# A change to a kernel

A Trainium2 kernel in raw Bass for eight cores. Each change is traced through the code before it is run; then its result is given, and at the end why.

## The inputs

From the reference program:

~~~python
kernel_name = 'mk_adaln_d1_jaxref_2048_d534ad'
def setup_inputs(seed: int = 0):
    np.random.seed(seed)
    _w = jnp.asarray
    def _L0_attn_setup():
        import jax, jax.numpy as jnp
        import numpy as np
        B, S, DIM = (2, 2048, 2048)
        NUM_HEADS, HEAD_DIM, KV_PER = (16, 128, 1)
        NUM_KV = NUM_HEADS * KV_PER
        QKV_OUT = (NUM_HEADS + 2 * NUM_KV) * HEAD_DIM
        key = jax.random.key(seed)
        k1, k2, k3 = jax.random.split(key, 3)
        x = jax.random.normal(k1, (B, S, DIM), dtype=jnp.float32)
        w_qkv = jax.random.normal(k2, (DIM, QKV_OUT), dtype=jnp.float32) * DIM ** (-0.5)
        w_out = jax.random.normal(k3, (NUM_HEADS * HEAD_DIM, DIM), dtype=jnp.float32) * (NUM_HEADS * HEAD_DIM) ** (-0.5)
        return {'x': x, 'w_qkv': w_qkv, 'w_out': w_out}
    _L0_attn_in = _L0_attn_setup()
    def _L0_ffn_setup():
        import jax, jax.numpy as jnp
        import numpy as np
        BLOCK_SIZE = 128
        TOP_K = 16
        key = jax.random.key(seed)
        ks = jax.random.split(key, 6)
        B, S, D = (4, 2048, 2048)
        I, R, NB = (8192, 128, 64)
        s = lambda k, shape, fan_in: jax.random.normal(k, shape, jnp.float32) * (1.0 / np.sqrt(fan_in))
        return {'x': jax.random.normal(ks[0], (B, S, D), jnp.float32), 'gate_w': s(ks[1], (I, D), D), 'up_w': s(ks[2], (I, D), D), 'down_w': s(ks[3], (D, I), I), 'router_w1': s(ks[4], (R, D), D), 'router_w2': s(ks[5], (NB, R), R)}
    _L0_ffn_in = _L0_ffn_setup()
    _L0_c = _w((lambda *s: np.random.randn(*s).astype(np.float32) * 0.05)(8, 2048))
    _L0_wmod = _w((lambda *s: np.random.randn(*s).astype(np.float32) * 0.05)(2048, 6 * 2048) * (2048 ** -0.5))
    _d = {
        "L0_attn_x": _L0_attn_in["x"],
        "L0_attn_w_qkv": _L0_attn_in["w_qkv"],
        "L0_attn_w_out": _L0_attn_in["w_out"],
        "L0_ffn_gate_w": _L0_ffn_in["gate_w"],
        "L0_ffn_up_w": _L0_ffn_in["up_w"],
        "L0_ffn_down_w": _L0_ffn_in["down_w"],
        "L0_ffn_router_w1": _L0_ffn_in["router_w1"],
        "L0_ffn_router_w2": _L0_ffn_in["router_w2"],
        "L0_c": _L0_c,
        "L0_wmod": _L0_wmod,
    }
    _x0 = _d["L0_attn_x"]
    _d["L0_attn_x"] = jax.random.normal(jax.random.fold_in(jax.random.key(seed), 1), (8, 2048, 2048), dtype=_x0.dtype)
    del _x0
    return _d
~~~

## The kernel

This version passes the check below.

~~~python
import numpy as np
import concourse.bass as bass
import concourse.mybir as mybir
from concourse.bass_utils import run_bass_kernel_spmd
F32 = mybir.dt.float32
BF16 = mybir.dt.bfloat16
AF = mybir.ActivationFunctionType
OP = mybir.AluOpType
AX = mybir.AxisListType.X
S, D, NT, NDC, H, I, NB = 2048, 2048, 16, 16, 16, 8192, 64
EXP_BIAS = -12.0
QK_SCALE = 1.0 / 128.0 ** 0.5
NSLOT = H * 32
GRP = 8
NGRP = NB // GRP
class Chain:
    def __init__(self, e, sem):
        self.e, self.sem, self.n = e, sem, 0
    def step(self, ins):
        ins.then_inc(self.sem, 1)
        self.n += 1
    def last(self):
        if self.n:
            self.e.wait_ge(self.sem, self.n)
class Fills:
    def __init__(self):
        self.v, self.q, self.k, self.tr = {}, {}, {}, {}
        self.n = 0
        for s in range(4):
            for t in range(4):
                self.v[0, 4 * s + t] = self.take()
            self.q[0, s] = self.take()
            self.k[0, s] = self.take()
        for s in range(NSLOT):
            if self.has_tr(s):
                self.tr[self.tr_of(s)] = self.take()
            if s % 2 == 0:
                f = self.at(s)
                if f:
                    kind, a, b = f
                    {"v": self.v, "q": self.q, "k": self.k}[kind][a, b] = self.take()
        self.tr[63] = self.take()
    def take(self):
        self.n += 1
        return self.n - 1
    @staticmethod
    def has_tr(s):
        return s % 8 == 2 and s >= 10
    @staticmethod
    def tr_of(s):
        return (s - 10) // 8
    @staticmethod
    def at(s):
        h, r = divmod(s, 32)
        j = r // 2
        if h < 14:
            if j % 2 == 1:
                return "v", h // 2 + 1, (h % 2) * 8 + j // 2
            j //= 2
        elif h == 15 or j >= 8:
            return None
        return ("q" if j < 4 else "k"), h + 1, j % 4
    @staticmethod
    def piece(s):
        k = {0: 0, 2: 1, 3: 2, 4: 3, 6: 4}.get(s % 8)
        return None if k is None or 5 * (s // 8) + k >= 256 else 5 * (s // 8) + k
    def w_last(self, w):
        return (self.q if w % 2 == 0 else self.k)[w // 2, 3]
FILL = Fills()
def ffn_round(r):
    first = ((0, 0), (0, 1), (0, 2), (1, 0), (1, 1), (1, 2), (0, 3), (1, 3))
    return first[r] if r < 8 else divmod(r, 4)
BLOCK_END = {}
for _r in range(4 * NB):
    BLOCK_END[ffn_round(_r)[0]] = _r
def build_nc():
    nc = bass.Bass("TRN2", target_bir_lowering=False)
    x_hbm = nc.dram_tensor("x", [S, D], F32, kind="ExternalInput").ap()
    c_h = nc.dram_tensor("c", [1, D], F32, kind="ExternalInput").ap()
    wmod_h = nc.dram_tensor("wmod", [6 * D, D], F32, kind="ExternalInput").ap()
    wqk_h = nc.dram_tensor("wqk", [H * 2 * 128, D], F32, kind="ExternalInput").ap()
    wv_h = nc.dram_tensor("wv", [8 * 128, 2 * D], F32, kind="ExternalInput").ap()
    wout_h = nc.dram_tensor("w_out", [4 * 128, 8192], F32, kind="ExternalInput").ap()
    wgu_h = nc.dram_tensor("wgu", [I, 2 * D], F32, kind="ExternalInput").ap()
    wd_h = nc.dram_tensor("wd", [I, D], F32, kind="ExternalInput").ap()
    r1_h = nc.dram_tensor("r1T", [128, D], F32, kind="ExternalInput").ap()
    r2_h = nc.dram_tensor("r2T", [128, NB], F32, kind="ExternalInput").ap()
    y_hbm = nc.dram_tensor("y", [S, D], F32, kind="ExternalOutput").ap()
    acc_h = nc.dram_tensor("acc", [S, D], F32, kind="Internal").ap()
    vec_h = nc.dram_tensor("vec", [2, D], F32, kind="Internal").ap()
    maskT_h = nc.dram_tensor("maskT", [NB, S], BF16, kind="Internal").ap()
    def alloc(name, shape, dt):
        return nc.alloc_sbuf_tensor(name, shape, dt).ap()
    ident = alloc("ident", [128, 128], BF16)
    identf = alloc("identf", [128, 128], F32)
    r2T = alloc("r2T_sb", [128, NB], F32)
    modv = alloc("modv", [128, 96], F32)
    parts = alloc("parts", [128, 256], F32)
    ca1 = alloc("ca1", [128, 16], F32)
    cb1 = alloc("cb1", [128, 16], F32)
    gcol = alloc("gcol", [128, 32], F32)
    gtmp = alloc("gtmp", [128, 32], F32)
    bnst = alloc("bnst", [128, 24], F32)
    mv = alloc("mv", [128, 32], F32)
    lnt = alloc("lnt", [128, 8], F32)
    rstd = alloc("rstd", [128, 16], F32)
    nmr = alloc("nmr", [128, 16], F32)
    inv4 = alloc("inv4", [128, 8], F32)
    m8 = alloc("m8", [128, 8], F32)
    R1 = alloc("R1", [128, 32768], BF16)
    R2 = alloc("R2", [128, 32768], BF16)
    M = alloc("M", [128, 37952], BF16)
    PS = nc.alloc_psum_tensor("PS", [128, 4096], F32).ap()
    def bank(i):
        return PS[:, 512 * i:512 * (i + 1)]
    def bankb(i):
        return bank(i).bitcast(BF16)
    def mb(byte, n):
        return M[:, byte // 2:byte // 2 + n]
    def mf(byte, n):
        return M[:, byte // 2:byte // 2 + 2 * n].bitcast(F32)
    hT = R1.rearrange("p (c t) -> p c t", c=16)
    combT = R2.rearrange("p (c t) -> p c t", c=16)
    h2T = combT
    x_a = [R2[:, 4096 * j:4096 * (j + 1)].bitcast(F32) for j in range(8)]
    pt = [mb(2048 * j, 1024) for j in range(2)]
    qT = [mb(4096 + 8192 * j, 2048) for j in range(2)]
    kT = [mb(8192 + 8192 * j, 2048) for j in range(2)]
    vv = [mb(20480 + 8256 * j, 4128).rearrange("p (t h j) -> p t h j", t=16, h=2) for j in range(2)]
    cst = [mb(36992 + 1024 * j, 512) for j in range(2)]
    wqk = [mb(39040 + 4096 * j, 2048).rearrange("p (c j) -> p c j", c=16) for j in range(3)]
    wv = [mb(51328 + 8192 * j, 4096).rearrange("p (c j) -> p c j", c=16) for j in range(2)]
    wm = [mb(67712 + 1024 * j, 512) for j in range(4)]
    silu_rep = mb(71808, 2048)
    wm_p = [mb(4096 + 4096 * j, 2048) for j in range(8)]
    c_rep = x_a[7]
    xs = [mf(b, 2048) for b in (51328, 59520, 4096, 20480, 12288)]
    ga_rep = mf(39040, 2048)
    lo = [mb(47232 + 1024 * j, 512) for j in range(4)]
    f32b = [mf(2048 * j, 512) for j in range(2)]
    r1f = xs[1]
    r1hi = mb(67712, 2048).rearrange("p (c j) -> p c j", c=16)
    r1lo = mb(71808, 2048).rearrange("p (c j) -> p c j", c=16)
    rr = mf(32832, 512)
    lg = mf(34880, 256)
    lz = mf(35904, 64)
    lz2 = mf(36160, 64)
    mask_tm = mb(36416, 256)
    mask_fm = mb(36928, 512)[0:64, :]
    wo = [R1[:, 8192 * j:8192 * (j + 1)].rearrange("p (c j) -> p c j", c=16) for j in range(4)]
    gu = [R1[:, 4096 * j:4096 * (j + 1)].rearrange("p (a c j) -> p a c j", a=2, c=16) for j in range(3)]
    hid = R1[:, 16384:32768].rearrange("p (b t) -> p b t", b=GRP)
    mrep = [mb(39040 + 1024 * j, 512) for j in range(8)]
    sil = [mb(28736 + 1024 * j, 512) for j in range(2)]
    um = [mb(30784 + 1024 * j, 512) for j in range(2)]
    wd = [mb(b + 4096 * j, 2048) for b in (4096, 51328) for j in range(4)]
    ys = [mf(20480, 2048), R1[:, 12288:16384].bitcast(F32), mf(67712, 2048)]
    gb_rep = [mf(0, 1024), mf(47232, 1024)]
    def sem(name):
        return nc.alloc_semaphore(name)
    s_gi, s_mk4 = sem("gp_init"), sem("mask_part")
    s_con, s_one, s_c, s_r2 = sem("con"), sem("ones"), sem("c_in"), sem("r2_in")
    s_dv = sem("dve_step")
    s_silu = sem("silu_c")
    s_wmp = [sem(f"wmp_in{j}") for j in range(8)]
    s_wm = [sem(f"wm_in{j}") for j in range(4)]
    s_mod, s_ca1, s_stt = sem("mod"), sem("ca1"), sem("mod_piece")
    s_xa = [sem(f"x_in{j}") for j in range(8)]
    s_var, s_rt, s_ln, s_xh = sem("ln_var"), sem("ln_root"), sem("ln_stat"), sem("xhat")
    s_t, s_ta, s_td = sem("x_tr"), sem("x_ev_act"), sem("x_ev_dve")
    s_wqk = [sem(f"wqk_in{j}") for j in range(3)]
    s_wv = [sem(f"wv_in{j}") for j in range(2)]
    s_u, s_ue = sem("fill_mm"), sem("fill_ev")
    s_s, s_exp, s_pv, s_cst = sem("s_mm"), sem("exp"), sem("pv_mm"), sem("norm")
    s_gc, s_vec, s_ga, s_gb = sem("gate_cols"), sem("vec_out"), sem("ga_in"), sem("gb_in")
    s_cb1 = sem("cb1")
    s_wo = [sem(f"wo_in{j}") for j in range(4)]
    s_r1, s_r1s = sem("r1_in"), sem("r1_split")
    s_op, s_x1 = sem("op_mm"), sem("x1")
    s_xs = [sem(f"xs_in{j}") for j in range(5)]
    s_xo = [sem(f"x1_out{j}") for j in range(5)]
    s_var2, s_rt2, s_ln2, s_xh2 = sem("ln2_var"), sem("ln2_root"), sem("ln2_stat"), sem("xhat2")
    s_t2, s_f, s_hi, s_lo = sem("h2_tr"), sem("h2_f32"), sem("h2_hi"), sem("h2_lo")
    s_z, s_rr, s_lg, s_mk = sem("rz_mm"), sem("rr"), sem("lg_mm"), sem("mask")
    s_mt, s_mf, s_mo = sem("mask_tr"), sem("mask_fm"), sem("mask_out")
    s_mr = [sem(f"mrep_in{j}") for j in range(8)]
    s_gu = [sem(f"gu_in{j}") for j in range(3)]
    s_wd = [sem(f"wd_in{j}") for j in range(8)]
    s_g, s_up, s_si, s_um, s_hid = sem("g_mm"), sem("u_mm"), sem("silu"), sem("um"), sem("hid")
    s_dn, s_y = sem("dn_mm"), sem("y_add")
    s_yi = [sem(f"y_in{j}") for j in range(3)]
    s_yo = [sem(f"y_out{j}") for j in range(3)]
    def pe_fill(e, u, kind, a, b, first, last):
        dst = bank(6 + u % 2)
        if first == 0:
            if u >= 2:
                e.wait_ge(s_ue, u - 1)
            if kind == "v":
                e.wait_ge(s_wv[a % 2], 16 * (a // 2 + 1))
            else:
                w = 2 * a + (kind == "k")
                e.wait_ge(s_wqk[w % 3], 16 * (w // 3 + 1))
        for dc in range(first, last):
            if kind == "v":
                mm = e.matmul(dst[:, 0:256], hT[:, dc, b * 128:(b + 1) * 128], wv[a % 2][:, dc, :],
                              start=(dc == 0), stop=(dc == 15))
            else:
                w = 2 * a + (kind == "k")
                mm = e.matmul(dst, wqk[w % 3][:, dc, :], hT[:, dc, b * 512:(b + 1) * 512],
                              start=(dc == 0), stop=(dc == 15))
        if last == 16:
            mm.then_inc(s_u, 1)
    def pe_head_tr(e, qi):
        u = FILL.tr[qi]
        e.wait_ge(s_ue, u - 1)
        e.wait_ge(s_cst, qi + 1)
        for st in range(4):
            mm = e.matmul(bankb(6 + u % 2)[:, st * 128:(st + 1) * 128],
                          cst[qi % 2][:, st * 128:(st + 1) * 128], ident,
                          start=(st == 0), stop=(st == 3), is_transpose=True)
        mm.then_inc(s_u, 1)
    def pe_x_tr(e, t, strip, dc):
        if t >= 4:
            e.wait_ge(s_ta if t % 2 == 0 else s_td, (t - 4) // 2 + 1)
        for k in range(4):
            i = 4 * strip + k
            if dc == 0:
                e.wait_ge(s_xh, i + 1)
            mm = e.matmul(bank(t % 4)[:, k * 128:(k + 1) * 128], x_a[i % 8][:, dc * 128:(dc + 1) * 128],
                          identf, start=(k == 0), stop=(k == 3), is_transpose=True)
        mm.then_inc(s_t, 1)
    def pe_scores(e, s):
        h, r = divmod(s, 32)
        q, g = divmod(r, 8)
        if s >= 2:
            e.wait_ge(s_exp, s - 1)
        if r == 0:
            e.wait_ge(s_ue, FILL.q[h, 3] + 1)
        if q == 0 and g % 2 == 0:
            e.wait_ge(s_ue, FILL.k[h, g // 2] + 1)
        for k in range(2):
            t = 2 * g + k
            mm = e.matmul(bank(2 * (s % 2) + k), kT[h % 2][:, t * 128:(t + 1) * 128],
                          qT[h % 2][:, q * 512:(q + 1) * 512], start=True, stop=True)
        mm.then_inc(s_s, 1)
    def pe_values(e, s):
        h, r = divmod(s, 32)
        q, g = divmod(r, 8)
        if h % 2 == 0 and q == 0:
            e.wait_ge(s_ue, FILL.v[h // 2, 2 * g + 1] + 1)
        if g == 0 and s:
            e.wait_ge(s_cst, s // 8)
        e.wait_ge(s_exp, s + 1)
        for k in range(2):
            for st in range(4):
                mm = e.matmul(bank(4 + st // 2)[:, (st % 2) * 129:(st % 2) * 129 + 129],
                              pt[s % 2][:, k * 512 + st * 128:k * 512 + (st + 1) * 128],
                              vv[(h // 2) % 2][:, 2 * g + k, h % 2, :],
                              start=(g == 0 and k == 0 and st % 2 == 0), stop=(g == 7 and k == 1),
                              skip_group_check=True)
        mm.then_inc(s_pv, 1)
    def pe_h2_tr(e, s, dc):
        t = 16 * s + dc
        if t >= 2:
            e.wait_ge(s_hi, t - 1)
        else:
            e.wait_ge(s_cst, 64)
        for k in range(4):
            i = 4 * s + k
            if dc == 0:
                e.wait_ge(s_xh2, i + 1)
            mm = e.matmul(bank(4 + t % 2)[:, k * 128:(k + 1) * 128], xs[i % 5][:, dc * 128:(dc + 1) * 128],
                          identf, start=(k == 0), stop=(k == 3), is_transpose=True)
        mm.then_inc(s_t2, 1)
        if dc >= 2:
            pe_router(e, s, dc - 2)
        if dc == 15:
            pe_router(e, s, 14)
            pe_router(e, s, 15)
    def pe_router(e, s, dc):
        t = 16 * s + dc
        if dc == 0:
            if s == 0:
                e.wait_ge(s_r1s, 8)
                e.wait_ge(s_ue, FILL.n)
            else:
                e.wait_ge(s_mf, s)
        e.wait_ge(s_hi, t + 1)
        hi_v = h2T[:, dc, s * 512:(s + 1) * 512]
        e.matmul(bank(6), r1hi[:, dc, :], hi_v, start=(dc == 0), stop=False)
        e.matmul(bank(6), r1lo[:, dc, :], hi_v, start=False, stop=False)
        e.wait_ge(s_lo, t + 1)
        e.matmul(bank(6), r1hi[:, dc, :], lo[t % 4], start=False, stop=(dc == 15)).then_inc(s_z, 1)
    def pe_logits(e, s):
        e.wait_ge(s_rr, s + 1)
        if s == 0:
            e.wait_ge(s_r2, 16)
            e.wait_ge(s_ue, FILL.n)
        else:
            e.wait_ge(s_mk, s)
        for tt in range(4):
            mm = e.matmul(bank(7)[:, tt * 64:(tt + 1) * 64], rr[:, tt * 128:(tt + 1) * 128], r2T,
                          start=True, stop=True, skip_group_check=True)
        mm.then_inc(s_lg, 1)
    def pe_mask_tr(e, s):
        e.wait_ge(s_mk, s + 1)
        for tt in range(4):
            mm = e.matmul(bankb(6)[0:64, tt * 128:(tt + 1) * 128], mask_tm[:, tt * 64:(tt + 1) * 64], ident,
                          start=(tt == 0), stop=(tt == 3), is_transpose=True)
        mm.then_inc(s_mt, 1)
    def pe(e):
        e.wait_ge(s_con, 4)
        t = 0
        for dc in range(NDC):
            for strip in range(2):
                pe_x_tr(e, t, strip, dc)
                t += 1
        u = 0
        for strip in range(4):
            if strip >= 2:
                for dc in range(NDC):
                    pe_x_tr(e, t, strip, dc)
                    t += 1
            done = (32, 32, 48, 64)[strip]
            e.wait_ge(s_ta, done // 2)
            e.wait_ge(s_td, done // 2)
            for k in range(4):
                pe_fill(e, u + k, "v", 0, 4 * strip + k, 0, 16)
            pe_fill(e, u + 4, "q", 0, strip, 0, 16)
            pe_fill(e, u + 5, "k", 0, strip, 0, 16)
            u += 6
        e.wait_ge(s_one, 2)
        pe_scores(e, 0)
        for s in range(NSLOT):
            if s + 1 < NSLOT:
                pe_scores(e, s + 1)
            if FILL.has_tr(s):
                pe_head_tr(e, FILL.tr_of(s))
            f = FILL.at(s - s % 2)
            if f:
                kind, a, b = f
                tile = {"v": FILL.v, "q": FILL.q, "k": FILL.k}[kind][a, b]
                pe_fill(e, tile, kind, a, b, 8 * (s % 2), 8 * (s % 2) + 8)
            pe_values(e, s)
        for i in range(NT):
            for n in range(4):
                k = 4 * i + n
                if k >= 4:
                    e.wait_ge(s_x1, k - 3)
                else:
                    e.wait_ge(s_exp, NSLOT)
                    e.wait_ge(s_wo[n], 16)
                if i % 4 == 0 and n == 0:
                    e.wait_ge(s_ue, FILL.tr[60 + i // 4] + 1)
                for c in range(16):
                    mm = e.matmul(bank(k % 4), combT[:, c, i * 128:(i + 1) * 128], wo[n][:, c, :],
                                  start=(c == 0), stop=(c == 15))
                mm.then_inc(s_op, 1)
                if k == 0:
                    pe_head_tr(e, 63)
                if i >= 4:
                    s = (i - 4) // 4
                    if i % 4 == 0 and n >= 2:
                        for dc in range(8 * n - 16, 8 * n - 8):
                            pe_h2_tr(e, s, dc)
                    if i % 4 == 1 and n == 0:
                        pe_logits(e, s)
                    if i % 4 == 1 and n == 3:
                        pe_mask_tr(e, s)
        for G in range(NGRP):
            for r in range(32 * G, 32 * G + 32):
                b, strip = ffn_round(r)
                if r < 2:
                    e.wait_ge(s_x1, 61 + 2 * r)
                else:
                    e.wait_ge(s_si, r - 1)
                e.wait_ge(s_gu[b % 3], 16 * (b // 3 + 1))
                e.wait_ge(s_hi, 16 * (strip + 1))
                for dc in range(16):
                    mm = e.matmul(bank(2 * (r % 2)), gu[b % 3][:, 0, dc, :],
                                  h2T[:, dc, strip * 512:(strip + 1) * 512],
                                  start=(dc == 0), stop=(dc == 15))
                mm.then_inc(s_g, 1)
                if r < 2:
                    e.wait_ge(s_x1, 62 + 2 * r)
                else:
                    e.wait_ge(s_um, r - 1)
                for dc in range(16):
                    mm = e.matmul(bank(2 * (r % 2) + 1), gu[b % 3][:, 1, dc, :],
                                  h2T[:, dc, strip * 512:(strip + 1) * 512],
                                  start=(dc == 0), stop=(dc == 15))
                mm.then_inc(s_up, 1)
                if 1 <= r <= 4:
                    for dc in range(4 * r - 4, 4 * r):
                        pe_h2_tr(e, 3, dc)
                if r == 5:
                    pe_logits(e, 3)
                if r == 6:
                    pe_mask_tr(e, 3)
            if G == 0:
                e.wait_ge(s_mf, 4)
            for i in range(NT):
                for n in range(4):
                    k = G * 64 + 4 * i + n
                    if k >= 4:
                        e.wait_ge(s_y, k - 3)
                    if i % 4 == 0 and n == 0:
                        e.wait_ge(s_hid, 32 * G + 29 + i // 4)
                    for b in range(GRP):
                        if i == 0 and n == 0:
                            e.wait_ge(s_wd[b], 16 * (G + 1))
                        mm = e.matmul(bank(4 + k % 4), hid[:, b, i * 128:(i + 1) * 128],
                                      wd[b][:, n * 512:(n + 1) * 512], start=(b == 0), stop=(b == GRP - 1))
                    mm.then_inc(s_dn, 1)
    def act_root(e, i, var, root):
        e.wait_ge(var, i + 1)
        e.activation(lnt[:, 1:2], lnt[:, 0:1], AF.Sqrt).then_inc(root, 1)
    def act_xhat(e, i):
        act_root(e, i, s_var, s_rt)
        e.wait_ge(s_ln, i + 1)
        e.activation(x_a[i % 8], x_a[i % 8], AF.Identity, scale=rstd[:, i:i + 1], bias=nmr[:, i:i + 1]
                     ).then_inc(s_xh, 1)
    def act_x_ev(e, t, strip, dc):
        e.wait_ge(s_t, t + 1)
        e.wait_ge(s_ca1, dc + 1)
        e.activation(hT[:, dc, strip * 512:(strip + 1) * 512], bank(t % 4), AF.Identity,
                     scale=ca1[:, dc:dc + 1], bias=modv[:, dc:dc + 1]).then_inc(s_ta, 1)
    def act_xhat2(e, i):
        e.wait_ge(s_ln2, i + 1)
        e.wait_ge(s_xo[i % 5], 16 * (i // 5 + 1))
        e.activation(xs[i % 5], xs[i % 5], AF.Identity, scale=rstd[:, i:i + 1], bias=nmr[:, i:i + 1]
                     ).then_inc(s_xh2, 1)
    def act_hi(e, s, dc):
        t = 16 * s + dc
        e.wait_ge(s_t2, t + 1)
        if t >= 2:
            e.wait_ge(s_lo, t - 1)
        else:
            e.wait_ge(s_cb1, 1)
        e.activation(f32b[t % 2], bank(4 + t % 2), AF.Identity, scale=cb1[:, dc:dc + 1],
                     bias=modv[:, 48 + dc:49 + dc]).then_inc(s_f, 1)
        e.activation(h2T[:, dc, s * 512:(s + 1) * 512], bank(4 + t % 2), AF.Identity,
                     scale=cb1[:, dc:dc + 1], bias=modv[:, 48 + dc:49 + dc]).then_inc(s_hi, 1)
    def act_rr(e, s):
        e.wait_ge(s_z, 16 * (s + 1))
        if s:
            e.wait_ge(s_lg, s)
        e.activation(rr, bank(6), AF.Silu).then_inc(s_rr, 1)
    def act(e):
        e.wait_ge(s_c, 16)
        e.activation(silu_rep, c_rep, AF.Silu).then_inc(s_silu, 1)
        for i in range(8):
            act_xhat(e, i)
        for dc in range(NDC):
            act_x_ev(e, 2 * dc, 0, dc)
        for i in range(8, 12):
            act_xhat(e, i)
        for dc in range(0, 8, 2):
            act_x_ev(e, 32 + dc, 2, dc)
        act_xhat(e, 12)
        for dc in range(8, 16, 2):
            act_x_ev(e, 32 + dc, 2, dc)
        for i in range(13, 16):
            act_xhat(e, i)
        for dc in range(0, 16, 2):
            act_x_ev(e, 48 + dc, 3, dc)
        for s in range(NSLOT):
            e.wait_ge(s_s, s + 1)
            if s >= 2:
                e.wait_ge(s_pv, s - 1)
            else:
                e.wait_ge(s_con, 5)
            e.activation(pt[s % 2], PS[:, 1024 * (s % 2):1024 * (s % 2) + 1024], AF.Exp,
                         bias=gtmp[:, 31:32], scale=QK_SCALE).then_inc(s_exp, 1)
        for i in range(NT):
            if i >= 4 and i % 4 == 0:
                for dc in range(16):
                    act_hi(e, i // 4 - 1, dc)
            act_root(e, i, s_var2, s_rt2)
            if i >= 4 and i % 4 == 0:
                act_rr(e, i // 4 - 1)
            act_xhat2(e, i)
        for r in range(4 * NB):
            if 2 <= r <= 5:
                for dc in range(4 * r - 8, 4 * r - 4):
                    act_hi(e, 3, dc)
            if r == 5:
                act_rr(e, 3)
            e.wait_ge(s_g, r + 1)
            if r >= 2:
                e.wait_ge(s_hid, r - 1)
            e.activation(sil[r % 2], bank(2 * (r % 2)), AF.Silu).then_inc(s_si, 1)
    def dve_var(e, c, i, done):
        c.last()
        c.step(e.bn_aggr(mv[:, 2 * i:2 * i + 2], bnst))
        c.last()
        e.tensor_scalar(lnt[:, 0:1], mv[:, 2 * i + 1:2 * i + 2], 1e-5, None, OP.add).then_inc(done, 1)
    def dve_rstd(e, c, i, var, root, done):
        ve, sd, r0, a, b = (lnt[:, j:j + 1] for j in range(5))
        e.wait_ge(root, i + 1)
        c.step(e.reciprocal(r0, sd))
        c.last()
        e.wait_ge(var, i + 1)
        c.step(e.scalar_tensor_tensor(a, r0, r0, ve, OP.mult, OP.mult))
        c.last()
        c.step(e.tensor_scalar(b, a, -0.5, 1.5, OP.mult, OP.add))
        c.last()
        c.step(e.tensor_mul(rstd[:, i:i + 1], r0, b))
        c.last()
        e.scalar_tensor_tensor(nmr[:, i:i + 1], mv[:, 2 * i:2 * i + 1], -1.0, rstd[:, i:i + 1],
                               OP.mult, OP.mult).then_inc(done, 1)
    def dve_stat(e, c, i):
        xt = x_a[i % 8]
        e.wait_ge(s_xa[i % 8], 16 * (i // 8 + 1))
        if i:
            e.wait_ge(s_ln, i)
        for q in range(4):
            c.step(e.bn_stats(bnst[:, 6 * q:6 * q + 6], xt[:, 512 * q:512 * (q + 1)]))
        dve_var(e, c, i, s_var)
    def dve_x_ev(e, t, strip, dc):
        e.wait_ge(s_t, t + 1)
        e.wait_ge(s_ca1, dc + 1)
        e.tensor_scalar(hT[:, dc, strip * 512:(strip + 1) * 512], bank(t % 4), ca1[:, dc:dc + 1],
                        modv[:, dc:dc + 1], OP.mult, OP.add).then_inc(s_td, 1)
    def dve_fill_ev(e, u, kind, a, b):
        e.wait_ge(s_u, u + 1)
        src = bank(6 + u % 2)
        if kind == "v":
            e.tensor_copy(vv[a % 2][:, b, :, 0:128], src[:, 0:256].rearrange("p (a c) -> p a c", a=2)
                          ).then_inc(s_ue, 1)
        else:
            dst = (qT if kind == "q" else kT)[a % 2]
            e.tensor_copy(dst[:, b * 512:(b + 1) * 512], src).then_inc(s_ue, 1)
    def dve_head_ev(e, qi):
        u = FILL.tr[qi]
        h, q = divmod(qi, 4)
        e.wait_ge(s_u, u + 1)
        e.tensor_copy(combT[:, h, q * 512:(q + 1) * 512], bankb(6 + u % 2)[:, 0:512]).then_inc(s_ue, 1)
    def dve_norm(e, c, qi):
        acc = PS[:, 2048:3072].rearrange("p (b r) -> p b r", b=2)[:, :, 0:258] \
            .rearrange("p b (a j) -> p b a j", a=2)
        iv = inv4[:, 4 * (qi % 2):4 * (qi % 2) + 4].rearrange("p (b a j) -> p b a j", b=2, a=2)
        e.wait_ge(s_pv, 8 * qi + 8)
        if qi >= 2:
            e.wait_ge(s_u, FILL.tr[qi - 2] + 1)
        c.step(e.reciprocal(iv, acc[:, :, :, 128:129]))
        c.last()
        e.tensor_tensor(cst[qi % 2].rearrange("p (b a j) -> p b a j", b=2, a=2), acc[:, :, :, 0:128],
                        iv.to_broadcast([128, 2, 2, 128]), OP.mult).then_inc(s_cst, 1)
    def dve_gates(e, c, g):
        src = modv[:, 32 + 48 * g:48 + 48 * g]
        ta, tb = gtmp[:, 0:16], gcol[:, 16 * g:16 * g + 16]
        c.last()
        c.step(e.tensor_scalar(ta, src, 0.0, 2.0, OP.is_ge, OP.mult))
        c.step(e.scalar_tensor_tensor(tb, src, -1.0, src, OP.mult, OP.max))
        c.last()
        c.step(e.tensor_scalar(ta, ta, -1.0, None, OP.add))
        c.last()
        e.scalar_tensor_tensor(tb, tb, 0.25, ta, OP.max, OP.mult).then_inc(s_gc, 1)
    def dve_x1(e, c, i, n):
        k = 4 * i + n
        if n == 0:
            e.wait_ge(s_xs[i % 5], 16 * (i // 5 + 1))
            if i == 0:
                e.wait_ge(s_ga, 16)
            else:
                e.wait_ge(s_ln2, i)
        e.wait_ge(s_op, k + 1)
        c.step(e.tensor_mul(bank(k % 4), bank(k % 4), ga_rep[:, n * 512:(n + 1) * 512]))
        c.last()
        xn = xs[i % 5][:, n * 512:(n + 1) * 512]
        e.tensor_add(xn, bank(k % 4), xn).then_inc(s_x1, 1)
        e.wait_ge(s_x1, k + 1)
        c.step(e.bn_stats(bnst[:, 6 * n:6 * n + 6], xn))
    def dve_ln2(e, c, i):
        dve_var(e, c, i, s_var2)
        dve_rstd(e, c, i, s_var2, s_rt2, s_ln2)
    def dve_lo(e, s, dc):
        t = 16 * s + dc
        e.wait_ge(s_f, t + 1)
        e.wait_ge(s_hi, t + 1)
        if t >= 4:
            e.wait_ge(s_z, t - 3)
        e.tensor_sub(lo[t % 4], f32b[t % 2], h2T[:, dc, s * 512:(s + 1) * 512]).then_inc(s_lo, 1)
    def dve_top(e, c, s):
        e.wait_ge(s_lg, s + 1)
        if s:
            e.wait_ge(s_mt, s)
        c.step(e.tensor_copy(lg, bank(7)[:, 0:256]))
        for tt in range(4):
            lgt = lg[:, tt * 64:(tt + 1) * 64]
            if tt:
                e.wait_ge(s_mk4, 3 * s + tt)
            elif s:
                e.wait_ge(s_mk, s)
            c.last()
            c.step(e.max(out=m8, in_=lgt))
            c.last()
            c.step(e.match_replace(out=lz, in_to_replace=m8, in_values=lgt, imm_value=-1e30))
            c.last()
            c.step(e.max(out=m8, in_=lz))
            c.last()
            c.step(e.match_replace(out=lz2, in_to_replace=m8, in_values=lz, imm_value=-1e30))
            c.last()
            e.tensor_tensor(mask_tm[:, tt * 64:(tt + 1) * 64], lgt, lz2, OP.not_equal
                            ).then_inc(s_mk4 if tt < 3 else s_mk, 1)
    def dve_mask_fm(e, s):
        e.wait_ge(s_mt, s + 1)
        if s:
            e.wait_ge(s_mo, 16 * s)
        e.tensor_copy(mask_fm, bankb(6)[0:64, 0:512]).then_inc(s_mf, 1)
    def dve_round(e, r):
        e.wait_ge(s_up, r + 1)
        e.wait_ge(s_mr[r % 8], 16 * (r // 8 + 1))
        b, strip = ffn_round(r)
        if r >= 2:
            e.wait_ge(s_hid, r - 1)
        e.tensor_mul(um[r % 2], bank(2 * (r % 2) + 1), mrep[r % 8]).then_inc(s_um, 1)
        e.wait_ge(s_um, r + 1)
        e.wait_ge(s_si, r + 1)
        if r // 32 and r % 32 == 0:
            e.wait_ge(s_dn, 64 * (r // 32))
        e.tensor_mul(hid[:, b % GRP, strip * 512:(strip + 1) * 512], um[r % 2], sil[r % 2]
                     ).then_inc(s_hid, 1)
    def dve(e):
        c = Chain(e, s_dv)
        e.memset(gtmp[:, 31:32], EXP_BIAS).then_inc(s_con, 1)
        e.wait_ge(s_silu, 1)
        t = 0
        for m in range(32):
            dc, half = divmod(m, 2)
            if m % 3 == 0 and m // 3 < 8:
                dve_stat(e, c, m // 3)
            if m % 3 == 1 and m // 3 < 8:
                dve_rstd(e, c, m // 3, s_var, s_rt, s_ln)
            e.wait_ge(s_wmp[m % 8], 16 * (m // 8 + 1))
            e.scalar_tensor_tensor(wm_p[m % 8], wm_p[m % 8], 1.0, silu_rep, OP.mult, OP.mult,
                                   accum_out=modv[:, 16 * half + dc:16 * half + dc + 1]).then_inc(s_mod, 1)
            if half == 1:
                e.wait_ge(s_mod, m + 1)
                e.tensor_scalar(ca1[:, dc:dc + 1], modv[:, 16 + dc:17 + dc], 1.0, None, OP.add
                                ).then_inc(s_ca1, 1)
                if dc >= 11:
                    dve_x_ev(e, 2 * (dc - 11) + 1, 1, dc - 11)
        for dc in range(5, NDC):
            dve_x_ev(e, 2 * dc + 1, 1, dc)
        e.memset(vv[0][:, :, :, 128:129], 1.0).then_inc(s_one, 1)
        e.memset(vv[1][:, :, :, 128:129], 1.0).then_inc(s_one, 1)
        e.wait_ge(s_one, 2)
        u = 0
        for strip in range(4):
            if strip >= 2:
                for dc in range(1, 16, 2):
                    dve_x_ev(e, 16 * strip + dc, strip, dc)
                    if strip == 2 and dc in (5, 13):
                        dve_stat(e, c, 12 + dc // 8)
                    if strip == 2 and dc in (7, 15):
                        dve_rstd(e, c, 12 + dc // 8, s_var, s_rt, s_ln)
            for k in range(4):
                dve_fill_ev(e, u + k, "v", 0, 4 * strip + k)
                if k == 0 and strip < 3:
                    dve_stat(e, c, (8, 10, 14)[strip])
                if k == 1 and strip < 3:
                    dve_rstd(e, c, (8, 10, 14)[strip], s_var, s_rt, s_ln)
                if k == 3 and strip < 3:
                    dve_stat(e, c, (9, 11, 15)[strip])
            dve_fill_ev(e, u + 4, "q", 0, strip)
            if strip < 3:
                dve_rstd(e, c, (9, 11, 15)[strip], s_var, s_rt, s_ln)
            dve_fill_ev(e, u + 5, "k", 0, strip)
            u += 6
        for s in range(NSLOT):
            if s % 2 == 1:
                f = FILL.at(s - 1)
                if f:
                    kind, a, b = f
                    tile = {"v": FILL.v, "q": FILL.q, "k": FILL.k}[kind][a, b]
                    dve_fill_ev(e, tile, kind, a, b)
            m = FILL.piece(s)
            if m is not None:
                q = m % 4
                e.wait_ge(s_wm[q], 16 * (m // 4 + 1))
                e.scalar_tensor_tensor(wm[q], wm[q], 1.0, silu_rep[:, q * 512:(q + 1) * 512],
                                       OP.mult, OP.mult, accum_out=parts[:, m:m + 1]).then_inc(s_stt, 1)
            if FILL.has_tr(s):
                dve_head_ev(e, FILL.tr_of(s))
            if s % 8 == 7:
                dve_norm(e, c, s // 8)
            if s == 104:
                e.wait_ge(s_stt, 64)
                c.step(e.reduce_sum(modv[:, 32:48], parts[:, 0:64].rearrange("p (t k) -> p t k", k=4), axis=AX))
                dve_gates(e, c, 0)
            if s == 412:
                e.wait_ge(s_stt, 256)
                c.step(e.reduce_sum(modv[:, 48:96], parts[:, 64:256].rearrange("p (t k) -> p t k", k=4),
                                    axis=AX))
                dve_gates(e, c, 1)
                e.tensor_scalar(cb1, modv[:, 64:80], 1.0, None, OP.add).then_inc(s_cb1, 1)
                c.last()
            if 456 <= s < 472 and s % 2 == 0:
                j = (s - 456) // 2
                cols = slice(512 * (j % 4), 512 * (j % 4) + 512)
                hi_v = r1hi.rearrange("p c j -> p (c j)")[:, cols]
                e.wait_ge(s_r1, 16)
                if j < 4:
                    e.tensor_copy(hi_v, r1f[:, cols]).then_inc(s_r1s, 1)
                else:
                    e.wait_ge(s_r1s, 4)
                    e.tensor_sub(r1lo.rearrange("p c j -> p (c j)")[:, cols], r1f[:, cols], hi_v
                                 ).then_inc(s_r1s, 1)
        dve_head_ev(e, 63)
        for i in range(NT):
            s = i // 4 - 1
            for n in range(4):
                dve_x1(e, c, i, n)
                if i >= 4 and i % 4 == 0 and n >= 2:
                    for dc in range(8 * n - 16, 8 * n - 8):
                        dve_lo(e, s, dc)
            dve_ln2(e, c, i)
            if i >= 4 and i % 4 == 0:
                dve_top(e, c, s)
            if i >= 5 and i % 4 == 1:
                dve_mask_fm(e, i // 4 - 1)
        for G in range(NGRP):
            for r in range(32 * G, 32 * G + 32):
                if r == 6:
                    dve_top(e, c, 3)
                    dve_mask_fm(e, 3)
                dve_round(e, r)
                if 1 <= r <= 4:
                    for dc in range(4 * r - 4, 4 * r):
                        dve_lo(e, 3, dc)
            if G == 0:
                e.wait_ge(s_gb, 32)
            for i in range(NT):
                k0 = G * 16 + i
                yt = ys[k0 % 3]
                e.wait_ge(s_yi[k0 % 3], 16 * (k0 // 3 + 1))
                for n in range(4):
                    k = 4 * k0 + n
                    bk = bank(4 + k % 4)
                    e.wait_ge(s_dn, k + 1)
                    c.step(e.tensor_mul(bk, bk, gb_rep[n // 2][:, (n % 2) * 512:(n % 2) * 512 + 512]))
                    c.last()
                    yn = yt[:, n * 512:(n + 1) * 512]
                    e.tensor_add(yn, bk, yn).then_inc(s_y, 1)
    def sp_x2(e, i):
        if i >= 5:
            e.wait_ge(s_t2, 16 * ((i - 5) // 4 + 1))
        e.dma_start(xs[i % 5], x_hbm[i * 128:(i + 1) * 128, :]).then_inc(s_xs[i % 5], 16)
    def sp_mask(e, r):
        b, strip = ffn_round(r)
        if r >= 8:
            e.wait_ge(s_hid, r - 7)
        e.dma_start(mrep[r % 8], maskT_h[b:b + 1, strip * 512:(strip + 1) * 512].broadcast_to([128, 512])
                    ).then_inc(s_mr[r % 8], 16)
    def sp_y_load(e, k):
        i = k % 16
        if k >= 3:
            e.wait_ge(s_yo[k % 3], 16 * (k // 3))
        if k >= 16:
            e.wait_ge(s_yo[(k - 16) % 3], 16 * ((k - 16) // 3 + 1))
        e.dma_start(ys[k % 3], acc_h[i * 128:(i + 1) * 128, :]).then_inc(s_yi[k % 3], 16)
    def sp_mask_out(e, s):
        e.wait_ge(s_mf, s + 1)
        e.dma_start(maskT_h[:, s * 512:(s + 1) * 512], mask_fm).then_inc(s_mo, 16)
    def sp(e):
        e.dma_start(c_rep, c_h.broadcast_to([128, D])).then_inc(s_c, 16)
        e.dma_start(r2T, r2_h).then_inc(s_r2, 16)
        for i in range(16):
            if i == 7:
                e.wait_ge(s_silu, 1)
            if i >= 8:
                e.wait_ge(s_t, 31 if i < 12 else 32)
            e.dma_start(x_a[i % 8], x_hbm[i * 128:(i + 1) * 128, :]).then_inc(s_xa[i % 8], 16)
        e.wait_ge(s_gc, 1)
        e.dma_start(vec_h[0:1, :].rearrange("a (k p) -> (a p) k", p=128), gcol[:, 0:16],
                    allow_slow_non_contiguous=True).then_inc(s_vec, 16)
        e.wait_ge(s_gc, 2)
        e.dma_start(vec_h[1:2, :].rearrange("a (k p) -> (a p) k", p=128), gcol[:, 16:32],
                    allow_slow_non_contiguous=True).then_inc(s_vec, 16)
        e.wait_ge(s_u, FILL.v[7, 15] + 1)
        e.dma_start(r1f, r1_h).then_inc(s_r1, 16)
        sp_x2(e, 0)
        e.wait_ge(s_u, FILL.k[15, 3] + 1)
        e.wait_ge(s_vec, 32)
        e.dma_start(ga_rep, vec_h[0:1, :].broadcast_to([128, D])).then_inc(s_ga, 16)
        e.wait_ge(s_pv, 448)
        sp_x2(e, 3)
        e.wait_ge(s_r1s, 8)
        sp_x2(e, 1)
        e.wait_ge(s_s, 480)
        sp_x2(e, 2)
        e.wait_ge(s_s, 512)
        sp_x2(e, 4)
        for i in range(NT):
            e.wait_ge(s_x1, 4 * (i + 1))
            e.dma_start(acc_h[i * 128:(i + 1) * 128, :], xs[i % 5]).then_inc(s_xo[i % 5], 16)
            if i >= 4 and i % 4 == 0:
                for j in range(i + 1, min(i + 5, NT)):
                    sp_x2(e, j)
            if i >= 5 and i % 4 == 1:
                sp_mask_out(e, i // 4 - 1)
        e.wait_ge(s_mo, 48)
        for r in range(6):
            sp_mask(e, r)
        e.wait_ge(s_vec, 32)
        e.wait_ge(s_z, 64)
        e.wait_ge(s_lo, 64)
        e.wait_ge(s_hi, 64)
        for hf in range(2):
            e.dma_start(gb_rep[hf], vec_h[1:2, hf * 1024:(hf + 1) * 1024].broadcast_to([128, 1024])
                        ).then_inc(s_gb, 16)
        sp_mask_out(e, 3)
        e.wait_ge(s_mo, 64)
        for j in range(5):
            e.wait_ge(s_xo[j], 16 * ((NT - 1 - j) // 5 + 1))
        e.wait_ge(s_t2, 64)
        e.wait_ge(s_op, 64)
        for r in range(6, 12):
            sp_mask(e, r)
        for G in range(NGRP):
            for r in range(max(12, 32 * G), 32 * G + 32):
                sp_mask(e, r)
            for i in range(NT):
                k = G * 16 + i
                if G == 0 and i == 0:
                    sp_y_load(e, 0)
                    sp_y_load(e, 1)
                e.wait_ge(s_y, 4 * (k + 1))
                dst = acc_h if G < NGRP - 1 else y_hbm
                e.dma_start(dst[i * 128:(i + 1) * 128, :], ys[k % 3]).then_inc(s_yo[k % 3], 16)
                if k + 2 < 16 * NGRP:
                    sp_y_load(e, k + 2)
        for j in range(3):
            e.wait_ge(s_yo[j], 16 * len([k for k in range(16 * NGRP) if k % 3 == j]))
    def gp_wqk(e, w):
        if w >= 3:
            e.wait_ge(s_u, FILL.w_last(w - 3) + 1)
        e.dma_start(wqk[w % 3].rearrange("p c j -> p (c j)"), wqk_h[w * 128:(w + 1) * 128, :]
                    ).then_inc(s_wqk[w % 3], 16)
    def gp_wv(e, p):
        if p >= 2:
            e.wait_ge(s_u, FILL.v[p - 2, 15] + 1)
        e.dma_start(wv[p % 2].rearrange("p c j -> p (c j)"), wv_h[p * 128:(p + 1) * 128, :]
                    ).then_inc(s_wv[p % 2], 16)
    def gp_wm(e, m):
        if m >= 4:
            e.wait_ge(s_stt, m - 3)
        j, q = divmod(m, 4)
        n = 32 + j
        e.dma_start(wm[m % 4], wmod_h[n * 128:(n + 1) * 128, q * 512:(q + 1) * 512]).then_inc(s_wm[m % 4], 16)
    def gp_gu(e, b):
        if b >= 3:
            e.wait_ge(s_up, BLOCK_END[b - 3] + 1)
        e.dma_start(gu[b % 3].rearrange("p a c j -> p (a c j)"), wgu_h[b * 128:(b + 1) * 128, :]
                    ).then_inc(s_gu[b % 3], 16)
    def gp(e):
        e.memset(ident, 0.0).then_inc(s_gi, 1)
        e.memset(identf, 0.0).then_inc(s_gi, 1)
        e.wait_ge(s_gi, 2)
        e.affine_select(out=ident, in_=ident, compare_op=OP.not_equal, fill=1.0, base=0,
                        pattern=[[-1, 128]], channel_multiplier=1).then_inc(s_con, 2)
        e.affine_select(out=identf, in_=identf, compare_op=OP.not_equal, fill=1.0, base=0,
                        pattern=[[-1, 128]], channel_multiplier=1).then_inc(s_con, 2)
        for m in range(32):
            if m >= 8:
                e.wait_ge(s_mod, m - 7)
            dc, half = divmod(m, 2)
            n = 16 * half + dc
            e.dma_start(wm_p[m % 8], wmod_h[n * 128:(n + 1) * 128, :]).then_inc(s_wmp[m % 8], 16)
            if m == 27:
                gp_wv(e, 0)
        gp_wqk(e, 0)
        gp_wqk(e, 1)
        gp_wqk(e, 2)
        gp_wv(e, 1)
        for m in range(4):
            gp_wm(e, m)
        for s in range(NSLOT):
            if s % 16 == 0 and s // 16 + 3 < 32:
                gp_wqk(e, s // 16 + 3)
            if s % 64 == 0 and s // 64 + 2 < 8:
                gp_wv(e, s // 64 + 2)
            m = FILL.piece(s)
            if m is not None and m + 4 < 256:
                gp_wm(e, m + 4)
        e.wait_ge(s_u, FILL.k[15, 3] + 1)
        for n in range(4):
            e.dma_start(wo[n].rearrange("p c j -> p (c j)"), wout_h[n * 128:(n + 1) * 128, :]
                        ).then_inc(s_wo[n], 16)
        e.wait_ge(s_op, 61)
        gp_gu(e, 0)
        e.wait_ge(s_op, 62)
        gp_gu(e, 1)
        gp_gu(e, 2)
        for b in range(NB):
            G, j = divmod(b, GRP)
            if j == 0:
                if G:
                    e.wait_ge(s_dn, 64 * G)
                else:
                    e.wait_ge(s_t2, 64)
            e.dma_start(wd[j], wd_h[b * 128:(b + 1) * 128, :]).then_inc(s_wd[j], 16)
            if b + 3 < NB:
                gp_gu(e, b + 3)
    with nc.Block() as block:
        @block.tensor
        def _(e):
            pe(e)
        @block.scalar
        def _(e):
            act(e)
        @block.vector
        def _(e):
            dve(e)
        @block.sync
        def _(e):
            sp(e)
        @block.gpsimd
        def _(e):
            gp(e)
    return nc
_CACHE = {}
def _get_nc():
    if "nc" not in _CACHE:
        _CACHE["nc"] = build_nc()
    return _CACHE["nc"]
def kernel(**inputs):
    nc = _get_nc()
    def arr(name):
        return np.asarray(inputs[name], dtype=np.float32)
    x = np.ascontiguousarray(arr("L0_attn_x"))
    c_all = np.ascontiguousarray(arr("L0_c"))
    w = arr("L0_attn_w_qkv").reshape(16, 128, 3, 16, 128)
    wqk = w[:, :, 0:2].transpose(3, 2, 1, 0, 4)
    wv = w[:, :, 2].reshape(16, 128, 8, 256).transpose(2, 1, 0, 3)
    wo = arr("L0_attn_w_out").reshape(16, 128, 4, 512).transpose(2, 1, 0, 3)
    g = arr("L0_ffn_gate_w").reshape(64, 128, 16, 128).transpose(0, 3, 2, 1)
    u = arr("L0_ffn_up_w").reshape(64, 128, 16, 128).transpose(0, 3, 2, 1)
    shared = {
        "wmod": np.ascontiguousarray(arr("L0_wmod").T),
        "wqk": np.ascontiguousarray(wqk).reshape(16 * 2 * 128, 2048),
        "wv": np.ascontiguousarray(wv).reshape(1024, 4096),
        "w_out": np.ascontiguousarray(wo).reshape(512, 8192),
        "wgu": np.ascontiguousarray(np.stack([g, u], axis=2)).reshape(8192, 4096),
        "wd": np.ascontiguousarray(arr("L0_ffn_down_w").T),
        "r1T": np.ascontiguousarray(arr("L0_ffn_router_w1").reshape(128, 16, 128).transpose(2, 1, 0)
                                    ).reshape(128, 2048),
        "r2T": np.ascontiguousarray(arr("L0_ffn_router_w2").T),
    }
    per_core = []
    for core in range(8):
        m = dict(shared)
        m["x"] = np.ascontiguousarray(x[core])
        m["c"] = np.ascontiguousarray(c_all[core:core + 1])
        per_core.append(m)
    res = run_bass_kernel_spmd(nc, per_core, core_ids=list(range(8)))
    return np.stack([res.results[i]["y"] for i in range(8)], axis=0)
~~~

## The check

Each version is built for the chip and then run in the instruction-level simulator with its race detector on. The run must end, and the outputs must be finite and agree with the reference within bounds. A version can fail by a data race, a semaphore race, a deadlock, NaN or inf, wrong values, a read of memory that it has not written, or a refusal by the build. The simulator fills memory that was never written with NaN and refuses most reads of bytes that still belong to an earlier tile.

## Change 1, to the kernel above

~~~diff
--- before.py
+++ after.py
@@ -180,7 +180,8 @@
     s_xs = [sem(f"xs_in{j}") for j in range(5)]
     s_xo = [sem(f"x1_out{j}") for j in range(5)]
     s_var2, s_rt2, s_ln2, s_xh2 = sem("ln2_var"), sem("ln2_root"), sem("ln2_stat"), sem("xhat2")
-    s_t2, s_f, s_hi, s_lo = sem("h2_tr"), sem("h2_f32"), sem("h2_hi"), sem("h2_lo")
+    s_t2, s_f, s_lo = sem("h2_tr"), sem("h2_f32"), sem("h2_lo")
+    s_hi, s_ho = sem("h2_hi_even"), sem("h2_hi_odd")
     s_z, s_rr, s_lg, s_mk = sem("rz_mm"), sem("rr"), sem("lg_mm"), sem("mask")
     s_mt, s_mf, s_mo = sem("mask_tr"), sem("mask_fm"), sem("mask_out")
     s_mr = [sem(f"mrep_in{j}") for j in range(8)]
@@ -261,8 +262,10 @@
         mm.then_inc(s_pv, 1)
     def pe_h2_tr(e, s, dc):
         t = 16 * s + dc
-        if t >= 2:
-            e.wait_ge(s_hi, t - 1)
+        if t >= 2 and t % 2 == 0:
+            e.wait_ge(s_hi, t // 2)
+        elif t >= 2:
+            e.wait_ge(s_f, t - 1)
         else:
             e.wait_ge(s_cst, 64)
         for k in range(4):
@@ -285,7 +288,7 @@
                 e.wait_ge(s_ue, FILL.n)
             else:
                 e.wait_ge(s_mf, s)
-        e.wait_ge(s_hi, t + 1)
+        e.wait_ge(s_hi if t % 2 == 0 else s_ho, t // 2 + 1)
         hi_v = h2T[:, dc, s * 512:(s + 1) * 512]
         e.matmul(bank(6), r1hi[:, dc, :], hi_v, start=(dc == 0), stop=False)
         e.matmul(bank(6), r1lo[:, dc, :], hi_v, start=False, stop=False)
@@ -375,7 +378,8 @@
                 else:
                     e.wait_ge(s_si, r - 1)
                 e.wait_ge(s_gu[b % 3], 16 * (b // 3 + 1))
-                e.wait_ge(s_hi, 16 * (strip + 1))
+                e.wait_ge(s_hi, 8 * (strip + 1))
+                e.wait_ge(s_ho, 8 * (strip + 1))
                 for dc in range(16):
                     mm = e.matmul(bank(2 * (r % 2)), gu[b % 3][:, 0, dc, :],
                                   h2T[:, dc, strip * 512:(strip + 1) * 512],
@@ -439,8 +443,9 @@
             e.wait_ge(s_cb1, 1)
         e.activation(f32b[t % 2], bank(4 + t % 2), AF.Identity, scale=cb1[:, dc:dc + 1],
                      bias=modv[:, 48 + dc:49 + dc]).then_inc(s_f, 1)
-        e.activation(h2T[:, dc, s * 512:(s + 1) * 512], bank(4 + t % 2), AF.Identity,
-                     scale=cb1[:, dc:dc + 1], bias=modv[:, 48 + dc:49 + dc]).then_inc(s_hi, 1)
+        if dc % 2 == 0:
+            e.activation(h2T[:, dc, s * 512:(s + 1) * 512], bank(4 + t % 2), AF.Identity,
+                         scale=cb1[:, dc:dc + 1], bias=modv[:, 48 + dc:49 + dc]).then_inc(s_hi, 1)
     def act_rr(e, s):
         e.wait_ge(s_z, 16 * (s + 1))
         if s:
@@ -578,7 +583,11 @@
     def dve_lo(e, s, dc):
         t = 16 * s + dc
         e.wait_ge(s_f, t + 1)
-        e.wait_ge(s_hi, t + 1)
+        if dc % 2 == 1:
+            e.tensor_copy(h2T[:, dc, s * 512:(s + 1) * 512], f32b[t % 2]).then_inc(s_ho, 1)
+            e.wait_ge(s_ho, t // 2 + 1)
+        else:
+            e.wait_ge(s_hi, t // 2 + 1)
         if t >= 4:
             e.wait_ge(s_z, t - 3)
         e.tensor_sub(lo[t % 4], f32b[t % 2], h2T[:, dc, s * 512:(s + 1) * 512]).then_inc(s_lo, 1)
@@ -807,7 +816,8 @@
         e.wait_ge(s_vec, 32)
         e.wait_ge(s_z, 64)
         e.wait_ge(s_lo, 64)
-        e.wait_ge(s_hi, 64)
+        e.wait_ge(s_hi, 32)
+        e.wait_ge(s_ho, 32)
         for hf in range(2):
             e.dma_start(gb_rep[hf], vec_h[1:2, hf * 1024:(hf + 1) * 1024].broadcast_to([128, 1024])
                         ).then_inc(s_gb, 16)
~~~

### Trace

1. The hunks, in order.
   - Semaphores: `s_hi` is renamed "h2_hi_even", and a new `s_ho` "h2_hi_odd" is allocated.
   - `pe_h2_tr`: for t >= 2, even t waits `s_hi` >= t//2 and odd t waits `s_f` >= t-1 before writing bank 4 + t%2.
   - `pe_router`: the wait before reading an h2T chunk is on `s_hi` or `s_ho`, at t//2 + 1.
   - FFN rounds: one wait of 16*(strip+1) becomes two of 8*(strip+1).
   - `act_hi`: the bf16 write to h2T remains only for even dc.
   - `dve_lo`: for odd dc, DVE copies `f32b[t % 2]` into h2T, increments `s_ho` and waits for it; even dc waits `s_hi`.
   - `sp`: the wait before loading `gb_rep` becomes `s_hi` 32 and `s_ho` 32.

2. Counts. t = 16*s + dc, so t and dc have the same parity. Each strip gives 8 even and 8 odd chunks, and four strips give 32 of each. For even t, the chunks 0, 2, ..., t number t//2 + 1: t=0 gives 1, t=30 gives 16, t=62 gives 32. For odd t, the chunks 1, 3, ..., t also number t//2 + 1: t=1 gives 1, t=31 gives 16, t=63 gives 32. Every wait in `pe_router` and `dve_lo` therefore names exactly its own chunk. The FFN's 8*(strip+1) runs 8, 16, 24, 32 and is reached exactly. Each semaphore has one producing engine: ACT for `s_hi`, DVE for `s_ho`, ACT for `s_f`. No other user of the old `s_hi` total remains in the listing.

3. PSUM reuse in `pe_h2_tr`. Can PE overwrite bank 5 while ACT still reads tile t-2? For odd t the only reader of the bank is now the activation into `f32b`, since the second activation is under `if dc % 2 == 0`. At t=3, `s_f` >= 2 means the f32 reads of tiles 0 and 1 are done. At t=17, `s_f` >= 16 covers tile 15. At t=63, `s_f` >= 62 covers tile 61. For even t, `s_hi` >= t//2 covers tile t-2: t=2 needs 1 (tile 0), t=16 needs 8 (tile 14), t=62 needs 31 (tile 60). The f32 read of that even tile precedes its hi read on ACT, whose queue is strict FIFO by the Trainium skill's PSUM page, and that read has its own increment just before. The banks are safe, and the odd tiles are released by exactly their last reader.

4. Which accesses follow on banks 4 and 5? The down projection writes them with k=0 and k=1 at G=0, with no `s_y` wait. PE has already passed round r=6, `ffn_round(6)` = (0, 3), which waits `s_hi` >= 32 and `s_ho` >= 32. The former covers tile 62 in bank 4. `s_ho` = 32 follows DVE's wait `s_f` >= 64, so ACT's read of tile 63 in bank 5 is finished too.

5. The new DVE copy. `e.tensor_copy(h2T[:, dc, ...], f32b[t % 2])` reads fp32 SBUF and writes bf16 SBUF, 512 elements on 128 partitions. That is a cast on VectorE between equal shapes, and legal. Its source is written by the activation counted in `s_f`, and `e.wait_ge(s_f, t + 1)` stands directly before it. The following `tensor_sub` reads the chunk just written; the Vector engine page of the Trainium skill warns that a same-engine read-after-write needs a semaphore. The wait `s_ho` >= t//2 + 1 supplies it. Both SBUF inputs of the subtraction start at partition 0, so the quadrant rule is met.

6. Does the DVE write hit bytes of `combT` that PE still reads? h2T is `combT`. For strip 0, the output projection reads those token columns at i=0..3, and the transposes of strip 0 are issued at i=4, n=2 and n=3. MATMULs complete in program order on PE, so `s_t2` follows those reads. ACT waits `s_t2` >= t+1 before raising `s_f`, and DVE waits `s_f`. The same chain covers strip 3, whose projection reads end at i=15 before FFN round 1. The old ACT writes relied on the same `s_t2`; DVE merely adds one link.

7. Lifetime of `f32b`. ACT refills slot t%2 after `s_lo` >= t-1, which means the subtraction of tile t-2 is done. The copy of that tile precedes the subtraction on DVE, with its completion awaited through `s_ho`. So t=3 cannot overwrite tile 1 while it is being copied. `gb_rep[0]` takes bytes 0 to 4095, the same place as both `f32b` slots; SP waits `s_lo` 64 with `s_hi` 32 and `s_ho` 32, which covers every read and write there.

8. Deadlock, since PE now depends on DVE for odd hi chunks. In `pe_router`, t=1 waits `s_ho` >= 1. DVE reaches `dve_lo(0, 1)` after `dve_x1(4, 2)`, whose matmul PE issues before any transpose of that strip. The copy waits only `s_f`, and its `s_z` wait comes later, at t=5 needing `s_z` >= 2. PE raises that in the router for t=1. ACT's f32 tile 3 needs `s_lo` >= 2, which DVE gives after tile 1 with no `s_z` condition. At t=7, the subtraction needs `s_z` >= 4, from the router of t=3, called after transpose t=5, before transpose 6. Transpose 5 needs `s_f` >= 4, i.e. tile 3, which depends on `s_lo` 2. Each dependency points to earlier tiles.
   The router already required `s_lo` for the same tile, so DVE's presence in its path is not a new cycle.

9. Strip 3 in the FFN. PE issues transposes 48..51 after round 1, up to 60..63 after round 4; ACT runs the matching `act_hi` at r=2..5 before its `s_g` wait; DVE runs `dve_lo` after rounds 1..4. Rounds 0..5 use strips 0, 1, 2, 0, 1, 2, so they ask at most 24, already reached. Round 6 asks 32, after all odd copies at DVE's round 4. `act_rr` for strip 3 waits `s_z` 64, which all these feed. No cycle appears.

10. Values. The odd hi part is now the bf16 cast of the fp32 affine result rather than ACT's direct bf16 output of the same affine expression; lo remains f32 minus the stored hi. The pair still sums to the fp32 value up to the bf16 rounding of `lo`, so router picks are not materially altered. All odd h2T chunks are written before PE reads them.

11. Weighing. Counting the allocations gives about 120 semaphores against the 256 on the core, of which some are reserved, so one more fits. The riskiest new access is PE's overwrite of bank 5 on the weaker `s_f` wait, closed by the odd activation into h2T being gone and by t-1 covering tile t-2. The DVE write over `combT` is closed by `s_t2` through `s_f`. No fault was found; the forecast is a pass.

Verdict before the run: it passes the check (chance of passing: 94 in 100).

### Result

The version passed the check. It also gave the right result on a Trainium2 chip.

## Why change 1 passed

A near version failed with a semaphore race:

~~~text
SemaphoreRace: DVE (I-32461) waits for semaphore $178 h2_hi >= 2, which can be met by DVE (I-32460) (incremented it to 2) and also by Activation (I-29176) (incremented it to 3): on hardware the wait may pass after either.
~~~

From that version to this one:

~~~diff
--- before.py
+++ after.py
@@ -181,5 +181,6 @@
     s_xo = [sem(f"x1_out{j}") for j in range(5)]
     s_var2, s_rt2, s_ln2, s_xh2 = sem("ln2_var"), sem("ln2_root"), sem("ln2_stat"), sem("xhat2")
-    s_t2, s_f, s_hi, s_lo = sem("h2_tr"), sem("h2_f32"), sem("h2_hi"), sem("h2_lo")
+    s_t2, s_f, s_lo = sem("h2_tr"), sem("h2_f32"), sem("h2_lo")
+    s_hi, s_ho = sem("h2_hi_even"), sem("h2_hi_odd")
     s_z, s_rr, s_lg, s_mk = sem("rz_mm"), sem("rr"), sem("lg_mm"), sem("mask")
     s_mt, s_mf, s_mo = sem("mask_tr"), sem("mask_fm"), sem("mask_out")
@@ -262,6 +263,8 @@
     def pe_h2_tr(e, s, dc):
         t = 16 * s + dc
-        if t >= 2:
-            e.wait_ge(s_hi, t - 1)
+        if t >= 2 and t % 2 == 0:
+            e.wait_ge(s_hi, t // 2)
+        elif t >= 2:
+            e.wait_ge(s_f, t - 1)
         else:
             e.wait_ge(s_cst, 64)
@@ -286,5 +289,5 @@
             else:
                 e.wait_ge(s_mf, s)
-        e.wait_ge(s_hi, t + 1)
+        e.wait_ge(s_hi if t % 2 == 0 else s_ho, t // 2 + 1)
         hi_v = h2T[:, dc, s * 512:(s + 1) * 512]
         e.matmul(bank(6), r1hi[:, dc, :], hi_v, start=(dc == 0), stop=False)
@@ -376,5 +379,6 @@
                     e.wait_ge(s_si, r - 1)
                 e.wait_ge(s_gu[b % 3], 16 * (b // 3 + 1))
-                e.wait_ge(s_hi, 16 * (strip + 1))
+                e.wait_ge(s_hi, 8 * (strip + 1))
+                e.wait_ge(s_ho, 8 * (strip + 1))
                 for dc in range(16):
                     mm = e.matmul(bank(2 * (r % 2)), gu[b % 3][:, 0, dc, :],
@@ -581,7 +585,8 @@
         e.wait_ge(s_f, t + 1)
         if dc % 2 == 1:
-            e.wait_ge(s_hi, t)
-            e.tensor_copy(h2T[:, dc, s * 512:(s + 1) * 512], f32b[t % 2]).then_inc(s_hi, 1)
-        e.wait_ge(s_hi, t + 1)
+            e.tensor_copy(h2T[:, dc, s * 512:(s + 1) * 512], f32b[t % 2]).then_inc(s_ho, 1)
+            e.wait_ge(s_ho, t // 2 + 1)
+        else:
+            e.wait_ge(s_hi, t // 2 + 1)
         if t >= 4:
             e.wait_ge(s_z, t - 3)
@@ -812,5 +817,6 @@
         e.wait_ge(s_z, 64)
         e.wait_ge(s_lo, 64)
-        e.wait_ge(s_hi, 64)
+        e.wait_ge(s_hi, 32)
+        e.wait_ge(s_ho, 32)
         for hf in range(2):
             e.dma_start(gb_rep[hf], vec_h[1:2, hf * 1024:(hf + 1) * 1024].broadcast_to([128, 1024])
~~~

The riskiest point is the odd chunk: DVE now writes h2T, and both DVE's `tensor_sub` and PE's router matmuls read it. What keeps it right is a counter with one producer: `.then_inc(s_ho, 1)` from DVE, then `e.wait_ge(s_ho, t // 2 + 1)`. `s_hi` is raised by ACT alone.

The near version let both engines raise `s_hi`. For t=1, DVE's copy took it to 2, and the next wait asked for >= 2. The message names that copy (I-32460) and an Activation increment (I-29176), which is ACT's hi write of tile 2: tile 0 makes the count 1, the copy of tile 1 makes it 2, and ACT's next increment makes it 3. That write waits only for `s_t2` >= 3 and `s_lo` >= 1. PE's transpose of tile 2 there waited for `s_hi` >= 1, and `s_lo` 1 comes from tile 0. Nothing orders it after the copy of tile 1, so either increment can supply the 2. The subtraction could then read chunk 1 before the copy lands (on a chip, not run). The Vector engine page says a same-engine read-after-write is not safe without a semaphore.

The rule, from the message: a wait must not be satisfiable by an increment that it did not count, unless that increment is ordered after the wait or after the increments that the wait counted. The bank release also holds: odd t waits `s_f` >= t-1.

The trace in hindsight. Step 2 decided it, with one producing engine per semaphore and t//2 + 1 naming each chunk; step 5 tied the `s_ho` wait to the same-engine read-after-write, and step 3 closed the bank reuse. Recounted: even and odd chunks are 32 each; tile 17 waits `s_f` >= 16, covering tile 15; tile 7 needs `s_z` >= 4 from the router of tile 3; the allocations come to 120 semaphores. The pass settles the deadlock doubt of steps 8 and 9 and, by the chip run, the value doubt of step 10. The trace did not spell out the failure that a shared counter would bring. No step rested on left-out lines.

To carry over. When part of a counted stream of writes moves to a second engine, check whether the other engine's next increment can meet a wait meant for the moved write; if nothing orders the two, one shared counter does not identify the write.
